# A change to a kernel

A Trainium2 kernel in raw Bass. Each change is traced through the code before it is run; then its result is given, and at the end why.

## The inputs

The reference program's inputs, by name, type and shape:

~~~text
x: float32 [4, 512, 256]
ctx_1024: float32 [4, 1024, 256]
mask_BxSxS2_bf1: bool [4, 512, 1024]
L0_xattn_w_sim: float32 [768]
L0_xattn_b_sim: float32 [1]
L0_xattn_W_qv: float32 [1024, 256]
L0_xattn_b_qv: float32 [256]
L0_ffn_gate_w: float32 [12, 256]
L0_ffn_expert_bias: float32 [12]
L0_ffn_w1: float32 [8, 512, 256]
L0_ffn_w2: float32 [8, 256, 512]
L1_xattn_Wq: float32 [256, 256]
L1_xattn_Wkv: float32 [256, 512]
L1_xattn_Wo: float32 [256, 256]
L1_ffn_Wg: float32 [256, 8]
L1_ffn_alpha: float32 [8]
L1_ffn_ln_w: float32 [8, 256]
L1_ffn_ln_b: float32 [8, 256]
L1_ffn_fc1_w: float32 [8, 256, 1024]
L1_ffn_fc1_b: float32 [8, 1024]
L1_ffn_fc2_w: float32 [8, 1024, 256]
L1_ffn_fc2_b: float32 [8, 256]
~~~

## The kernel

This version passes the check below. Parts that the changes do not touch are left out, as marked.

~~~python
from contextlib import ExitStack
import numpy as np
import concourse.bass as bass
from concourse import mybir
F32 = mybir.dt.float32
BF16 = mybir.dt.bfloat16
I32 = mybir.dt.int32
U8 = mybir.dt.uint8
ALU = mybir.AluOpType
ACT = mybir.ActivationFunctionType
AX = mybir.AxisListType
ds = bass.ds
P = 128
B, S, D = 4, 512, 256
M = 1024
T = B * S // P
TB = S // P
KD = D // P
JC = M // P
H, HD = 4, 64
E = 8
NB = (2 * T * P - E) // P + E
# ... lines 23 to 28 stand in the diff
C_BEFORE = C_ONES + P
C_ROW = C_BEFORE + P
# ... lines 31 to 52 left out
def apart(m, eng):
    eng.sem_inc(m.s_apart[eng is m.nc.vector], 1)
class Mem:
    pass
def load_phase(nc, m, dram):
    s_in = m.s_const
    with nc.Block() as block:
        @block.sync
        def _(sp):
            sp.dma_start(m.x[:], dram["x"].rearrange("(t p) d -> p t d", p=P)).then_inc(s_in, 16)
# ... lines 63 to 72 stand in the diff
                nc.vector.bn_stats(m.bn[:, ds(g, 1), :].rearrange("p a s -> p (a s)"),
                                   m.x[:, ds(g, 1), :].rearrange("p a d -> p (a d)")).then_inc(s_st, 1)
            dve.wait_ge(s_st, T)
            mean_e, m2_e, mean_o, m2_o = (m.bn[:, :, k] for k in (1, 2, 4, 5))
            nc.vector.tensor_tensor(m.mean2[:], mean_e, mean_o, ALU.add).then_inc(s_v, 1)
            nc.vector.tensor_tensor(m.diff[:], mean_e, mean_o, ALU.subtract).then_inc(s_v, 1)
            nc.vector.tensor_tensor(m.m2[:], m2_e, m2_o, ALU.add).then_inc(s_v, 1)
            dve.wait_ge(s_v, 3)
            nc.vector.tensor_scalar(m.mean[:], m.mean2[:], 0.5, None, ALU.mult).then_inc(s_v, 1)
            nc.vector.scalar_tensor_tensor(m.dd[:], m.diff[:], 0.25, m.diff[:], ALU.mult, ALU.mult).then_inc(s_v, 1)
            dve.wait_ge(s_v, 5)
            nc.vector.scalar_tensor_tensor(m.var[:], m.m2[:], 1.0 / D, m.dd[:], ALU.mult, ALU.add).then_inc(s_v, 1)
            dve.wait_ge(s_sq, 1)
            nc.vector.reciprocal(m.rstd[:], m.std[:]).then_inc(s_v, 1)
        @block.scalar
        def _(act):
            act.wait_ge(s_v, 6)
            nc.scalar.activation(m.std[:], m.var[:], ACT.Sqrt, bias=m.const[:, C_EPS:C_EPS + 1]).then_inc(s_sq, 1)
def normalise(nc, m, out, g):
    return nc.vector.tensor_scalar(out, m.x[:, ds(g, 1), :].rearrange("p a d -> p (a d)"),
# ... lines 93 to 98 stand in the diff
        enc_t = [sb(f"enc_t{q}", [P, KD, S]) for q in range(2)]
        u_t = [sb(f"u_t{q}", [P, KD, S]) for q in range(2)]
        ctx_t = [sb(f"ctx_t{q}", [P, KD, M]) for q in range(2)]
        ctx_n = [sb(f"ctx_n{q}", [P, JC, D]) for q in range(2)]
        prob = [sb(f"prob{q}", [P, M]) for q in range(2)]
# ... lines 104 to 111 left out
        nmax = sb("nmax", [P, T])
        rsum = sb("rsum", [P, T])
        rinv = sb("rinv", [P, T])
# ... lines 115 to 123 left out
        sc = [ps(f"sc{q}", [P, M]) for q in range(2)]
        tp = [ps(f"tp{q}", [P, S]) for q in range(2)]
        av = [ps(f"av{q}", [P, S]) for q in range(2)]
        small, proj = sc[0], sc[1]
        ident = m.const[:, C_IDENT:C_IDENT + P]
        ones = m.const[:, C_ONES:C_ONES + P]
        names = ("w_in enc_ready enc_tp enc_t_ready u_t_ready ctx_free qk_done max_done "
# ... lines 131 to 139 stand in the diff
                sp.dma_start(wsim[:], dram["w_sim"]).then_inc(s["w_in"], 16)
                sp.dma_start(bsim[:], dram["b_sim"].partition_broadcast(P)).then_inc(s["w_in"], 16)
                sp.dma_start(wqv[:], dram["W_qv"].rearrange("(c p) d -> p c d", p=P)).then_inc(s["w_in"], 16)
                sp.dma_start(bqv[:], dram["b_qv"].partition_broadcast(P)).then_inc(s["w_in"], 16)
                for b in range(B):
                    if b >= 2:
                        sp.wait_ge(s["av_done"], KD * (b - 1))
                    sp.dma_start(ctx_t[b % 2][:], dram["ctx_t"][:, b * M:(b + 1) * M]
                                 .rearrange("(k p) j -> p k j", p=P)).then_inc(ctx_t_in[b % 2], 16)
                    sp.dma_start(ctx_n[b % 2][:], dram["ctx"][b * M:(b + 1) * M, :]
                                 .rearrange("(j p) d -> p j d", p=P)).then_inc(ctx_n_in[b % 2], 16)
# ... lines 151 to 153 left out
            @block.tensor
            def _(pe):
                pe.wait_ge(s["w_in"], 64)
                with pe.Fori(0, B // 2) as pair:
                    for q in range(2):
# ... lines 159 to 167 left out
                        pe.wait_ge(ctx_t_in[q], pair * 16 + 16)
                        pe.wait_ge(s["u_t_ready"], b * KD + KD)
                        pe.wait_ge(s["enc_t_ready"], b * KD + KD)
                        def scores(t):
                            pe.wait_ge(s["exp_done"], g0 + t + 1)
                            if t == 1:
                                pe.wait_ge(s["upd_ready"], b + 1)
                            for half in range(2):
                                for k in range(KD):
                                    mm = nc.tensor.matmul(sc[t % 2][:, half * 512:(half + 1) * 512],
                                                          u_t[q][:, k, t * P:(t + 1) * P],
                                                          ctx_t[q][:, k, half * 512:(half + 1) * 512],
                                                          start=(k == 0), stop=(k == KD - 1))
                            mm.then_inc(s["qk_done"], 1)
                        def turn(t):
                            pe.wait_ge(s["prob_ready"], g0 + t + 1)
                            pe.wait_ge(s["ev_lo"], g0 + t + 1)
                            for j in range(JC // 2):
                                mm = nc.tensor.transpose(tp[0][:, j * P:(j + 1) * P],
                                                         prob[t % 2][:, j * P:(j + 1) * P], ident)
                            mm.then_inc(s["tp_lo"], 1)
                            pe.wait_ge(s["ev_hi"], g0 + t + 2)
                            for j in range(JC // 2):
                                mm = nc.tensor.transpose(tp[1][:, j * P:(j + 1) * P],
                                                         prob[t % 2][:, 512 + j * P:512 + (j + 1) * P], ident)
                            mm.then_inc(s["tp_hi"], 1)
# ... lines 194 to 197 left out
                        pe.wait_ge(s["exp_done"], g0 + TB + 1)
# ... lines 199 to 205 left out
                        nc.tensor.transpose(small[0:1, 8:8 + P], mrow[:], ident).then_inc(s["mrow_tp"], 1)
                        pe.wait_ge(ctx_n_in[q], pair * 16 + 16)
                        pe.wait_ge(s["ev_lo"], g0 + TB + 1)
                        pe.wait_ge(s["ev_hi"], g0 + TB + 2)
# ... lines 210 to 238 left out
            def _(act):
                act.sem_inc(s["exp_done"], 2)
                act.sem_inc(s["ev_lo"], 1)
                act.sem_inc(s["hq_a"], 1)
                with act.Fori(0, B // 2) as pair:
                    for q in range(2):
# ... lines 245 to 248 left out
                        for t in range(TB):
# ... lines 250 to 252 left out
                            nc.scalar.activation(prob[t % 2][:], sc[t % 2][:], ACT.Exp, bias=nmax[:, ds(g, 1)],
                                                 accum_out=rsum[:, ds(g, 1)]).then_inc(s["exp_done"], 1)
# ... lines 255 to 263 left out
                        nc.scalar.activation(bexp[:], mtot[:], ACT.Exp, bias=ngmax[:],
                                             accum_out=bsum[:]).then_inc(s["bexp_ready"], 1)
# ... lines 266 to 268 left out
            def _(dve):
                dve.sem_inc(s["ev_hi"], 2)
                dve.sem_inc(s["hq_d"], 1)
                dve.sem_inc(s["upd_ready"], 1)
                dve.sem_inc(s["x_ready"], 1)
                dve.wait_ge(s["w_in"], 64)
                with dve.Fori(0, B // 2) as pair:
                    for q in range(2):
# ... lines 277 to 283 left out
                        def maximum(t):
                            dve.wait_ge(s["qk_done"], g0 + t + 1)
                            nc.vector.tensor_reduce(nmax[:, ds(g0 + t, 1)], sc[t % 2][:], AX.X, ALU.max,
                                                    negate=True).then_inc(s["max_done"], 1)
                        def scale(t):
                            dve.wait_ge(s["exp_done"], g0 + t + 3)
                            nc.vector.reciprocal(rinv[:, ds(g0 + t, 1)], rsum[:, ds(g0 + t, 1)]).then_inc(s["inv_done"], 1)
                            dve.wait_ge(s["inv_done"], g0 + t + 1)
                            nc.vector.tensor_scalar(prob[t % 2][:], prob[t % 2][:], rinv[:, ds(g0 + t, 1)], None,
                                                    ALU.mult).then_inc(s["prob_ready"], 1)
                        def evict(t):
                            dve.wait_ge(s["tp_hi"], g0 + t + 1)
                            nc.vector.tensor_copy(prob_t[:, JC // 2:JC, t * P:(t + 1) * P],
                                                  tp[1][:].rearrange("p (j i) -> p j i", i=P)).then_inc(s["ev_hi"], 1)
# ... lines 298 to 327 left out
                        for half in range(2):
# ... lines 329 to 340 left out
                            nc.vector.tensor_tensor(m.x[:, ds(g0 + 2 * half, 2), :], m.x[:, ds(g0 + 2 * half, 2), :],
                                                    upd[:, h2, :], ALU.add).then_inc(s["x_ready"], 1)
            @block.gpsimd
            def _(pool):
                with pool.Fori(0, B // 2) as pair:
                    for q in range(2):
                        b = pair * 2 + q
                        pool.wait_ge(s["hq_a"], b + 2)
                        pool.wait_ge(s["hq_d"], b + 2)
# ... lines 350 to 355 stand in the diff
        xn_t = sb("xn_t", [P, KD, S])
        ctx_t = [sb(f"ctx_t{q}", [P, KD, M]) for q in range(2)]
        mask = [sb(f"mask{q}", [P, TB, M], U8) for q in range(2)]
        mfin = sb("mfin", [P, TB, M], BF16)
        minf = sb("minf", [P, TB, M], BF16)
# ... lines 361 to 377 stand in the diff
        proj = sc[1]
        ident = m.const[:, C_IDENT:C_IDENT + P]
# ... lines 380 to 388 stand in the diff
                sp.dma_start(wq[:], dram["Wq"].rearrange("(k p) d -> p k d", p=P)).then_inc(s["w_in"], 16)
                sp.dma_start(wkv[:], dram["Wkv"].rearrange("(k p) d -> p k d", p=P)).then_inc(s["w_in"], 16)
                sp.dma_start(wo[:], dram["Wo"].rearrange("(k p) d -> p k d", p=P)).then_inc(s["w_in"], 16)
                for b in range(B):
# ... lines 393 to 396 left out
                    sp.dma_start(ctx_t[b % 2][:], dram["ctx_t"][:, b * M:(b + 1) * M]
                                 .rearrange("(k p) j -> p k j", p=P)).then_inc(ctx_t_in[b % 2], 16)
                    sp.dma_start(mask[b % 2][:], dram["mask"][b * S:(b + 1) * S, :]
                                 .rearrange("(t p) j -> p t j", p=P)).then_inc(mask_in[b % 2], 16)
                for e in range(E):
                    sp.dma_start(m.w2_1[:, e, :, :], dram["w2_1"][e].rearrange("(c p) d -> p c d", p=P)).then_inc(m.s_w2, 16)
            @block.gpsimd
            def _(pool):
                pool.sem_inc(s["minf_ready"], 1)
                with pool.Fori(0, B // 2) as pair:
                    for q in range(2):
                        b = pair * 2 + q
                        pool.wait_ge(mask_in[q], pair * 16 + 16)
# ... lines 410 to 415 left out
                        nc.gpsimd.tensor_scalar(minf[:], mfin[:], 10.0, 1.0, ALU.mult, ALU.mult).then_inc(s["minf_ready"], 1)
            @block.tensor
            def _(pe):
                pe.wait_ge(s["w_in"], 48)
                with pe.Fori(0, B // 2) as pair:
                    for q in range(2):
                        b, g0 = pair * 2 + q, pair * (2 * TB) + q * TB
                        u0 = pair * (2 * UB) + q * UB
# ... lines 424 to 429 left out
                        pe.wait_ge(ctx_t_in[q], pair * 16 + 16)
                        pe.wait_ge(s["exp_done"], u0 + 2)
# ... lines 432 to 446 left out
                        for c in range(2):
                            pe.wait_ge(s["k_ready"], b * KD + KD)
                            for j in range(JC // 2):
                                for k in range(KD):
                                    jj = c * (JC // 2) + j
                                    mm = nc.tensor.matmul(sc[c][:, j * D:(j + 1) * D], ctx_t[q][:, k, jj * P:(jj + 1) * P],
# ... lines 453 to 455 left out
                        def scores(u):
                            h, t = divmod(u, TB)
                            rows = slice((h % 2) * HD, (h % 2 + 1) * HD)
                            if u == 0:
                                pe.wait_ge(s["v_a"], b + 1)
                            elif u == 1:
                                pe.wait_ge(s["v_d"], b + 1)
                            else:
                                pe.wait_ge(s["max_done"], u0 + u - 1)
                            for half in range(2):
                                hs = slice(half * 512, (half + 1) * 512)
                                mm = nc.tensor.matmul(sc[t % 2][:, hs], q_t[rows, h // 2, t * P:(t + 1) * P],
                                                      k_t[rows, h // 2, hs], start=True, stop=True)
                            mm.then_inc(s["qk_done"], 1)
                        def turn(u):
                            pe.wait_ge(s["prob_ready"], u0 + u + 1)
# ... lines 472 to 483 stand in the diff
                            pe.wait_ge(s["ev_hi"], u0 + (h + 1) * TB + 2)
                            rows = slice((h % 2) * HD, (h % 2 + 1) * HD)
                            for j in range(JC):
# ... lines 487 to 500 stand in the diff
                                mm = nc.tensor.matmul(proj[:, t * D:(t + 1) * D], att_t[:, k, t * P:(t + 1) * P], wo[:, k, :],
# ... lines 502 to 504 left out
            @block.scalar
            def _(act):
                act.sem_inc(s["exp_done"], 2)
                act.sem_inc(s["ev_lo"], 1)
                act.sem_inc(s["att_ready"], 2)
                with act.Fori(0, B // 2) as pair:
                    for q in range(2):
                        b = pair * 2 + q
                        u0 = pair * (2 * UB) + q * UB
# ... lines 514 to 516 left out
                        nc.scalar.activation(k_t[:, 0, :], sc[0][:], ACT.Copy).then_inc(s["k_ready"], 1)
                        for c in range(KD):
                            act.wait_ge(s["q_done"], b * KD + c + 1)
                            nc.scalar.activation(q_t[:, c, :], av[c][:], ACT.Copy,
                                                 scale=float(HD) ** -0.5).then_inc(s["q_ready"], 1)
# ... lines 522 to 538 stand in the diff
                        nc.scalar.activation(att_t[:, 1, :], av[1][:], ACT.Copy).then_inc(s["att_ready"], 1)
            @block.vector
            def _(dve):
                dve.sem_inc(s["ev_hi"], 2)
                dve.sem_inc(s["x_ready"], 2)
                with dve.Fori(0, B // 2) as pair:
                    for q in range(2):
                        b, g0 = pair * 2 + q, pair * (2 * TB) + q * TB
                        u0 = pair * (2 * UB) + q * UB
# ... lines 548 to 552 left out
                        nc.vector.tensor_copy(k_t[:, 1, :], sc[1][:]).then_inc(s["k_ready"], 1)
                        dve.wait_ge(s["kv_done"], b * 4 + 4)
# ... lines 555 to 571 stand in the diff
                            nc.vector.tensor_scalar(prob[w][:], prob[w][:], rinv[:, w:w + 1], None, ALU.mult).then_inc(s["prob_ready"], 1)
                        def evict(u):
                            t = u % TB
# ... lines 575 to 588 stand in the diff
                            nc.vector.tensor_tensor(xs, xs, proj[:, half * 2 * D:(half + 1) * 2 * D]
                                                    .rearrange("p (t d) -> p t d", d=D), ALU.add).then_inc(s["x_ready"], 1)
def experts(nc, m, dram, layer):
    first = layer == 0
    ne = 12 if first else E
    F = 512 if first else 1024
    FC = F // P
# ... lines 596 to 601 stand in the diff
        ones = m.const[:, C_ONES:C_ONES + P]
        before = m.const[:, C_BEFORE:C_BEFORE + P]
        gate_slot = sb("gate_slot", [P, NBX])
        row_slot = sb("row_slot", [P, NBX], I32)
        expert_of = sb("expert_of", [1, NBX], I32)
# ... lines 607 to 638 left out
        pos_i = [sr(f"pos_i{k}", [P, T], I32) for k in range(2)]
        lane_i = [sr(f"lane_i{k}", [P, T], I32) for k in range(2)]
        lane = [sr(f"lane{k}", [P, T]) for k in range(2)]
        blk_i = [sr(f"blk_i{k}", [P, T], I32) for k in range(2)]
# ... lines 643 to 651 left out
        alpha = sr("alpha", [P, E])
        xn_all = sr("xn_all", [P, T, D])
# ... lines 654 to 659 stand in the diff
        hid = sb("hid", [P, F])
        hid_t = sb("hid_t", [P, FC, P])
# ... lines 662 to 664 left out
        yps = ps("yps", [P, 512])
# ... lines 666 to 675 stand in the diff
                sp.dma_start(gw[:], dram["gate_0" if first else "gate_1"].rearrange("(k p) e -> p k e", p=P)).then_inc(s["w_in"], 16)
                if first:
                    sp.dma_start(ebias[:], dram["ebias"].partition_broadcast(P)).then_inc(s["w_in"], 16)
                else:
                    sp.dma_start(alpha[:], dram["alpha"].partition_broadcast(P)).then_inc(s["w_in"], 16)
                    sp.dma_start(b1[:], dram["b1"]).then_inc(s["bias_in"], 16)
                    sp.dma_start(b2[:], dram["b2"].partition_broadcast(P)).then_inc(s["bias_in"], 16)
                    sp.dma_start(ln_w[:], dram["ln_w"]).then_inc(s["bias_in"], 16)
                    sp.dma_start(ln_b[:], dram["ln_b"]).then_inc(s["bias_in"], 16)
# ... lines 685 to 687 left out
                sp.dma_start(dram["rows"][0:T * P, :].rearrange("(t p) d -> p t d", p=P), xn_all[:]).then_inc(s["xn_out"], 16)
                sp.dma_start(dram["rows"][T * P:(T + 1) * P, :], xn_all[:, 0, :]).then_inc(s["xn_out"], 16)
                if first:
                    sp.wait_ge(s["route_ready"], 1)
                sp.dma_start(dram["acc"][0:T * P, :].rearrange("(t p) d -> p t d", p=P), m.x[:]).then_inc(s["xn_out"], 16)
                sp.dma_start(dram["acc"][T * P:(T + 1) * P, :], m.x[:, 0, :]).then_inc(s["xn_out"], 16)
                sp.wait_ge(s["xn_out"], 64)
            @block.tensor
# ... lines 696 to 721 left out
            def _(act):
                act.sem_inc(s["xn_kept"], 2)
# ... lines 724 to 732 left out
                nc.scalar.activation(e2[:], dlog[:], ACT.Exp).then_inc(s["exp_ready"], 1)
            @block.vector
            def _(dve):
                dve.sem_inc(s["logit_ready"], 2)
# ... lines 737 to 841 left out
                after(V.tensor_copy(row_slot[:], rowf[:]))
                dve.sem_inc(s["route_ready"], 1)
        with nc.Block() as block:
            @block.sync
            def _(sp):
                sp.wait_ge(s["added"], 16 * NB)
                src = dram["acc"][0:T * P, :]
                if first:
                    sp.dma_start(m.x[:], src.rearrange("(t p) d -> p t d", p=P)).then_inc(s["out_done"], 16)
                else:
                    sp.dma_start(dram["out"], src).then_inc(s["out_done"], 16)
                sp.wait_ge(s["out_done"], 16)
            @block.gpsimd
            def _(pool):
                def gather(n, q):
                    nc.gpsimd.tensor_copy(rows[q][:], row_slot[:, ds(n, 1)]).then_inc(s["rows_ready"], 1)
                    pool.wait_ge(s["rows_ready"], n + 1)
                    apart(m, pool)
# ... lines 860 to 877 stand in the diff
            def _(pe):
# ... lines 879 to 883 left out
                def expert(n):
                    return pe.value_load(expert_of[0:1, ds(n, 1)], min_val=0, max_val=E - 1)
                def turn_in(n, q, turn):
                    pe.wait_ge(gathered[q], turn * 16 + 16)
                    pe.wait_ge(s["xg_t_ready"], n + 1)
                    for k in range(KD):
                        mm = nc.tensor.transpose(tpx[0][:, k * P:(k + 1) * P], xg[q][:, k * P:(k + 1) * P], ident)
                    mm.then_inc(s["xg_tp"], 1)
                def up(n):
                    e = expert(n)
                    pe.wait_ge(s["xg_t_ready"], n + 2)
                    pe.wait_ge(s["hid_ready"], n + 1)
                    for c in range(F // 512):
                        for k in range(KD):
                            mm = nc.tensor.matmul(hps[:, c * 512:(c + 1) * 512], xg_t[:, k, :],
                                                  w1[:, ds(e, 1), k, c * 512:(c + 1) * 512].rearrange("p a f -> p (a f)"),
                                                  start=(k == 0), stop=(k == KD - 1))
                    mm.then_inc(s["up_done"], 1)
                def turn_hidden(n):
                    pe.wait_ge(s["hid_ready"], n + 2)
                    for half, done in enumerate(("hid_tp_lo", "hid_tp_hi")):
                        pe.wait_ge(s["hid_t_ready"], n * 2 + half + 1)
                        for c in range(FC // 2):
                            at = half * (FC // 2) + c
                            mm = nc.tensor.transpose(hps_t[half][:, c * P:(c + 1) * P], hid[:, at * P:(at + 1) * P], ident)
                        mm.then_inc(s[done], 1)
                def down(n):
                    e = expert(n)
                    pe.wait_ge(s["yb_ready" if not first else "y_ready"], n + 1)
                    for c in range(FC):
                        if c % (FC // 2) == 0:
                            pe.wait_ge(s["hid_t_ready"], n * 2 + c // (FC // 2) + 3)
                        mm = nc.tensor.matmul(yps[:, 0:D], hid_t[:, c, :], w2[:, ds(e, 1), c, :].rearrange("p a d -> p (a d)"),
                                              start=(c == 0), stop=(c == FC - 1))
                    mm.then_inc(s["down_done"], 1)
                turn_in(0, 0, 0)
                up(0)
                turn_in(1, 1, 0)
# ... lines 922 to 938 stand in the diff
                act.sem_inc(s["hid_t_ready"], 2)
                if not first:
                    act.wait_ge(s["bias_in"], 64)
                with act.Fori(0, NB) as n:
                    if not first:
                        e = act.value_load(expert_of[0:1, ds(n, 1)], min_val=0, max_val=E - 1)
                    for half in range(2):
                        src = hps_t[half][:, 0:F // 2].rearrange("p (c t) -> p c t", t=P)
                        c0 = half * (FC // 2)
                        if half == 0:
                            act.wait_ge(s["hid_tp_lo"], n + 1)
                        else:
                            act.wait_ge(s["hid_tp_hi"], n + 2)
                        if first:
                            op = nc.scalar.activation(hid_t[:, c0:c0 + FC // 2, :], src, ACT.Silu)
                        else:
                            for c in range(FC // 2):
                                op = nc.scalar.activation(hid_t[:, c0 + c, :], src[:, c, :], ACT.Gelu_apprx_tanh,
                                                          bias=b1[:, ds(e, 1), c0 + c])
                        op.then_inc(s["hid_t_ready"], 1)
            @block.vector
# ... lines 960 to 965 stand in the diff
                    return None if first else dve.value_load(expert_of[0:1, ds(n, 1)], min_val=0, max_val=E - 1)
                def take_in(n):
                    e = expert(n)
                    dve.wait_ge(s["xg_tp"], n + 1)
                    if first:
                        nc.vector.tensor_copy(xg_t[:], tpx[0][:, 0:D].rearrange("p (k t) -> p k t", k=KD)).then_inc(s["xg_t_ready"], 1)
                    else:
                        for k in range(KD):
                            op = nc.vector.tensor_scalar(xg_t[:, k, :], tpx[0][:, k * P:(k + 1) * P],
                                                         ln_w[:, ds(e, 1), k], ln_b[:, ds(e, 1), k], ALU.mult, ALU.add)
                        op.then_inc(s["xg_t_ready"], 1)
                def take_hidden(n):
                    dve.wait_ge(s["up_done"], n + 1)
                    dve.wait_ge(s["hid_tp_hi"], n + 1)
                    nc.vector.tensor_copy(hid[:], hps[:, 0:F]).then_inc(s["hid_ready"], 1)
# ... lines 981 to 986 stand in the diff
                    else:
                        dve.wait_ge(s["y_ready"], n + 1)
                        nc.vector.tensor_tensor(yb[:], yps[:, 0:D], b2[:, ds(e, 1), :].rearrange("p a d -> p (a d)"),
                                                ALU.add).then_inc(s["yb_ready"], 1)
                        dve.wait_ge(s["yb_ready"], n + 2)
                        nc.vector.tensor_scalar(y[q][:], yb[:], gate, None, ALU.mult).then_inc(s["y_ready"], 1)
                take_in(0)
                take_hidden(0)
                take_in(1)
# ... lines 996 to 1010 stand in the diff
    with ExitStack() as top:
        m.sem = lambda name: top.enter_context(nc.semaphore(name))
        sb = lambda n, s, d=F32: top.enter_context(nc.sbuf_tensor(n, s, d))
# ... lines 1014 to 1016 left out
        m.mean2, m.diff, m.m2, m.mean, m.dd, m.var, m.std, m.rstd = (
            sb(n, [P, T]) for n in "mean2 diff m2 mean dd var std rstd".split())
        m.nc = nc
        m.s_apart = [m.sem("apart_pool"), m.sem("apart_dve")]
        m.s_const = m.sem("const_in")
        m.s_w0 = m.sem("w0_in")
        m.s_w1 = m.sem("w1_in")
        m.s_w2 = m.sem("w2_in")
        load_phase(nc, m, dram)
        with ExitStack() as weights:
# ... lines 1027 to 1042 stand in the diff
    import concourse.bacc as bacc
    from concourse.bass_utils import run_bass_kernel_spmd
    arr = lambda a: np.ascontiguousarray(np.asarray(a))
    ctx = arr(ctx_1024).reshape(B * M, D)
    host = {
# ... lines 1048 to 1051 left out
        "mask": arr(mask_BxSxS2_bf1).reshape(B * S, M).view(np.uint8),
# ... lines 1053 to 1073 left out
    dram = {n: nc.dram_tensor(f"in_{n}", a.shape, mybir.dt.from_np(a.dtype), kind="ExternalInput").ap()
            for n, a in host.items()}
    dram["rows"] = nc.dram_tensor("rows", [(T + 1) * P, D], F32, kind="Internal").ap()
    dram["acc"] = nc.dram_tensor("acc", [(T + 1) * P, D], F32, kind="Internal").ap()
    dram["out"] = nc.dram_tensor("out_x", [B * S, D], F32, kind="ExternalOutput").ap()
# ... lines 1079 to 1081 left out
~~~

## The check

Each version is built for the chip and then run in the instruction-level simulator with its race detector on. The run must end, and the outputs must be finite and agree with the reference within bounds. A version can fail by a data race, a semaphore race, a deadlock, NaN or inf, wrong values, a read of memory that it has not written, or a refusal by the build. The simulator fills memory that was never written with NaN and refuses most reads of bytes that still belong to an earlier tile.

## Change 1, to the kernel above

~~~diff
--- before.py
+++ after.py
@@ -23,6 +23,7 @@
 NBX = NB + 1
 EPS = 1e-5
 BIG = 3e38
+PB = 4
 LANES = 3
 C_IDENT = 0
 C_ONES = C_IDENT + P
@@ -63,10 +64,8 @@
             sp.dma_start(m.const[:], dram["const"]).then_inc(s_in, 16)
             sp.wait_ge(s_in, 32)
 def layer_norm_stats(nc, m, tag):
-    s_st = m.sem(f"{tag}_bn_done")
-    s_v = m.sem(f"{tag}_stat_step")
-    s_sq = m.sem(f"{tag}_sqrt_done")
-    with nc.Block() as block:
+    with (nc.semaphore(f"{tag}_bn_done") as s_st, nc.semaphore(f"{tag}_stat_step") as s_v,
+          nc.semaphore(f"{tag}_sqrt_done") as s_sq, nc.Block() as block):
         @block.vector
         def _(dve):
             with dve.Fori(0, T) as g:
@@ -93,6 +92,7 @@
                                    m.mean[:, ds(g, 1)], m.rstd[:, ds(g, 1)], ALU.subtract, ALU.mult)
 def attention0(nc, m, dram):
     with ExitStack() as ctx:
+        sem = lambda n: nc.alloc_semaphore(name=n)
         sb = lambda n, s, d=F32: ctx.enter_context(nc.sbuf_tensor("a_" + n, s, d))
         ps = lambda n, s: ctx.enter_context(nc.psum_tensor("a_" + n, s, F32))
         enc = [sb(f"enc{q}", [P, TB, D]) for q in range(2)]
@@ -131,9 +131,9 @@
                  "exp_done inv_done prob_ready tp_lo tp_hi ev_lo ev_hi av_done hq_a hq_d prod_ready a_done "
                  "mtot_ready mrow_ready mrow_tp ngmax1_ready ngmax_bc ngmax_ready bexp_ready hc_done "
                  "binv_ready hc_ready wenc_ready proj_done upd_half upd_ready x_ready").split()
-        s = {n: m.sem("a_" + n) for n in names}
-        ctx_t_in = [m.sem(f"a_ctx_t_in{q}") for q in range(2)]
-        ctx_n_in = [m.sem(f"a_ctx_n_in{q}") for q in range(2)]
+        s = {n: sem("a_" + n) for n in names}
+        ctx_t_in = [sem(f"a_ctx_t_in{q}") for q in range(2)]
+        ctx_n_in = [sem(f"a_ctx_n_in{q}") for q in range(2)]
         with nc.Block() as block:
             @block.sync
             def _(sp):
@@ -350,6 +350,7 @@
                         nc.gpsimd.tensor_tensor(prod_t[:], enc_t[q][:], hq_t[:], ALU.mult).then_inc(s["prod_ready"], 1)
 def attention1(nc, m, dram):
     with ExitStack() as ctx:
+        sem = lambda n: nc.alloc_semaphore(name=n)
         sb = lambda n, s, d=F32: ctx.enter_context(nc.sbuf_tensor("c_" + n, s, d))
         ps = lambda n, s: ctx.enter_context(nc.psum_tensor("c_" + n, s, F32))
         xn = [sb(f"xn{q}", [P, TB, D]) for q in range(2)]
@@ -361,17 +362,17 @@
         q_t = sb("q_t", [P, KD, S])
         k_t = sb("k_t", [P, KD, M])
         v = sb("v", [P, JC, D])
-        prob = [sb(f"prob{q}", [P, M]) for q in range(2)]
+        prob = [sb(f"prob{q}", [P, M]) for q in range(PB)]
         prob_t = sb("prob_t", [P, JC, S])
         att_t = sb("att_t", [P, KD, S])
         wq = sb("wq", [P, KD, D])
         wkv = sb("wkv", [P, KD, 2 * D])
         wo = sb("wo", [P, KD, D])
         UB = H * TB
-        max_ = sb("max", [P, 2])
-        nmax = sb("nmax", [P, 2])
-        rsum = sb("rsum", [P, 2])
-        rinv = sb("rinv", [P, 2])
+        max_ = sb("max", [P, PB])
+        nmax = sb("nmax", [P, PB])
+        rsum = sb("rsum", [P, PB])
+        rinv = sb("rinv", [P, PB])
         sc = [ps(f"sc{q}", [P, M]) for q in range(2)]
         tp = [ps(f"tp{q}", [P, S]) for q in range(2)]
         av = [ps(f"av{q}", [P, S]) for q in range(2)]
@@ -380,9 +381,9 @@
         names = ("w_in mfin_ready minf_ready xn_ready xn_tp xn_ev_a xn_ev_d q_done q_ready "
                  "kv_done k_ready v_a v_d qk_done max_done nmax_ready exp_done inv_done prob_ready "
                  "tp_lo tp_hi ev_lo ev_hi av_done att_ready proj_done x_ready").split()
-        s = {n: m.sem("c_" + n) for n in names}
-        ctx_t_in = [m.sem(f"c_ctx_t_in{q}") for q in range(2)]
-        mask_in = [m.sem(f"c_mask_in{q}") for q in range(2)]
+        s = {n: sem("c_" + n) for n in names}
+        ctx_t_in = [sem(f"c_ctx_t_in{q}") for q in range(2)]
+        mask_in = [sem(f"c_mask_in{q}") for q in range(2)]
         with nc.Block() as block:
             @block.sync
             def _(sp):
@@ -472,12 +473,12 @@
                             pe.wait_ge(s["ev_lo"], u0 + u + 1)
                             for j in range(JC // 2):
                                 mm = nc.tensor.transpose(tp[0][:, j * P:(j + 1) * P],
-                                                         prob[u % 2][:, j * P:(j + 1) * P], ident)
+                                                         prob[u % PB][:, j * P:(j + 1) * P], ident)
                             mm.then_inc(s["tp_lo"], 1)
                             pe.wait_ge(s["ev_hi"], u0 + u + 2)
                             for j in range(JC // 2):
                                 mm = nc.tensor.transpose(tp[1][:, j * P:(j + 1) * P],
-                                                         prob[u % 2][:, 512 + j * P:512 + (j + 1) * P], ident)
+                                                         prob[u % PB][:, 512 + j * P:512 + (j + 1) * P], ident)
                             mm.then_inc(s["tp_hi"], 1)
                         def values(h):
                             pe.wait_ge(s["ev_lo"], u0 + (h + 1) * TB + 1)
@@ -487,14 +488,13 @@
                                 mm = nc.tensor.matmul(av[h // 2][rows, :], v[:, j, h * HD:(h + 1) * HD], prob_t[:, j, :],
                                                       start=(j == 0), stop=(j == JC - 1))
                             mm.then_inc(s["av_done"], 1)
-                        scores(0)
-                        for u in range(1, UB):
-                            scores(u)
-                            turn(u - 1)
-                            if u % TB == 0:
-                                values(u // TB - 1)
-                        turn(UB - 1)
-                        values(H - 1)
+                        for u in range(UB + 2):
+                            if u < UB:
+                                scores(u)
+                            if u >= 2:
+                                turn(u - 2)
+                            if u >= 2 and (u - 2) % TB == TB - 1:
+                                values((u - 2) // TB)
                         pe.wait_ge(s["att_ready"], b * KD + 2 * KD)
                         for t in range(TB):
                             for k in range(KD):
@@ -522,17 +522,18 @@
                         act.wait_ge(s["kv_done"], b * 4 + 3)
                         nc.scalar.activation(v[:, 0:JC // 2, :], sc[0][:].rearrange("p (j d) -> p j d", d=D),
                                              ACT.Copy).then_inc(s["v_a"], 1)
-                        for u in range(UB + 1):
+                        for u in range(UB + 2):
                             if u < UB:
+                                w = u % PB
                                 act.wait_ge(s["nmax_ready"], u0 + u + 1)
-                                nc.scalar.activation(prob[u % 2][:], prob[u % 2][:], ACT.Exp, bias=nmax[:, u % 2:u % 2 + 1],
-                                                     accum_out=rsum[:, u % 2:u % 2 + 1]).then_inc(s["exp_done"], 1)
-                            if u:
-                                t = (u - 1) % TB
-                                act.wait_ge(s["tp_lo"], u0 + u)
+                                nc.scalar.activation(prob[w][:], prob[w][:], ACT.Exp, bias=nmax[:, w:w + 1],
+                                                     accum_out=rsum[:, w:w + 1]).then_inc(s["exp_done"], 1)
+                            if u >= 2:
+                                t = (u - 2) % TB
+                                act.wait_ge(s["tp_lo"], u0 + u - 1)
                                 nc.scalar.activation(prob_t[:, 0:JC // 2, t * P:(t + 1) * P],
                                                      tp[0][:].rearrange("p (j i) -> p j i", i=P), ACT.Copy).then_inc(s["ev_lo"], 1)
-                            if u == UB // 2 + 2:
+                            if u == UB // 2 + 3:
                                 act.wait_ge(s["av_done"], b * H + 2)
                                 nc.scalar.activation(att_t[:, 0, :], av[0][:], ACT.Copy).then_inc(s["att_ready"], 1)
                         act.wait_ge(s["av_done"], b * H + 4)
@@ -555,17 +556,18 @@
                         nc.vector.tensor_copy(v[:, JC // 2:JC, :], sc[1][:].rearrange("p (j d) -> p j d", d=D)).then_inc(s["v_d"], 1)
                         dve.wait_ge(s["minf_ready"], b + 2)
                         def maximum(u):
-                            t, w = u % TB, u % 2
+                            t, w = u % TB, u % PB
                             dve.wait_ge(s["qk_done"], u0 + u + 1)
-                            dve.wait_ge(s["ev_hi"], u0 + u + 1)
+                            if u >= PB - 2:
+                                dve.wait_ge(s["ev_hi"], u0 + u + 3 - PB)
                             apart(m, dve)
-                            nc.vector.tensor_tensor_reduce(out=prob[w][:], in0=sc[w][:], in1=minf[:, t, :], scale=1.0,
+                            nc.vector.tensor_tensor_reduce(out=prob[w][:], in0=sc[u % 2][:], in1=minf[:, t, :], scale=1.0,
                                                            scalar=-BIG, op0=ALU.add, op1=ALU.max,
                                                            accum_out=max_[:, w:w + 1]).then_inc(s["max_done"], 1)
                             dve.wait_ge(s["max_done"], u0 + u + 1)
                             nc.vector.tensor_scalar(nmax[:, w:w + 1], max_[:, w:w + 1], -1.0, None, ALU.mult).then_inc(s["nmax_ready"], 1)
                         def scale(u):
-                            w = u % 2
+                            w = u % PB
                             dve.wait_ge(s["exp_done"], u0 + u + 3)
                             nc.vector.reciprocal(rinv[:, w:w + 1], rsum[:, w:w + 1]).then_inc(s["inv_done"], 1)
                             dve.wait_ge(s["inv_done"], u0 + u + 1)
@@ -575,14 +577,13 @@
                             dve.wait_ge(s["tp_hi"], u0 + u + 1)
                             nc.vector.tensor_copy(prob_t[:, JC // 2:JC, t * P:(t + 1) * P],
                                                   tp[1][:].rearrange("p (j i) -> p j i", i=P)).then_inc(s["ev_hi"], 1)
-                        maximum(0)
-                        for u in range(UB):
-                            if u >= 1:
-                                evict(u - 1)
-                            if u + 1 < UB:
-                                maximum(u + 1)
-                            scale(u)
-                        evict(UB - 1)
+                        for u in range(UB + 2):
+                            if u < UB:
+                                maximum(u)
+                            if 1 <= u <= UB:
+                                scale(u - 1)
+                            if u >= 2:
+                                evict(u - 2)
                         for half in range(2):
                             dve.wait_ge(s["proj_done"], b * 2 + half + 1)
                             xs = m.x[:, ds(g0 + 2 * half, 2), :]
@@ -596,6 +597,7 @@
     w1, w2 = (m.w1_0, m.w2_0) if first else (m.w1_1, m.w2_1)
     tag = "b_" if first else "d_"
     with ExitStack() as ctx:
+        sem = lambda n: nc.alloc_semaphore(name=n)
         sb = lambda n, s, d=F32: ctx.enter_context(nc.sbuf_tensor(tag + n, s, d))
         ps = lambda n, s: ctx.enter_context(nc.psum_tensor(tag + n, s, F32))
         ident = m.const[:, C_IDENT:C_IDENT + P]
@@ -654,6 +656,7 @@
         scratch.close()
         xg = [sb(f"xg{q}", [P, D]) for q in range(LANES)]
         rows = [sb(f"rows{q}", [P, 1], I32) for q in range(LANES)]
+        add_rows = [sb(f"add_rows{q}", [P, 1], I32) for q in range(LANES)]
         y = [sb(f"y{q}", [P, D]) for q in range(LANES)]
         yb = sb("yb", [P, D])
         xg_t = sb("xg_t", [P, KD, P])
@@ -666,10 +669,10 @@
         lps = [yps, ps("mps", [P, 512])]
         names = ("w_in xn_ready xn_tp xn_t_ready logit_done logit_ready xn_kept step tot_ready exp_ready "
                  "lane_ready val_ready lane_used map_done route_ready xn_out "
-                 "bias_in rows_ready xg_tp xg_t_ready up_done hid_ready hid_tp_lo hid_tp_hi "
-                 "hid_t_ready down_done yb_ready y_ready added out_done").split()
-        s = {n: m.sem(tag + n) for n in names}
-        gathered = [m.sem(f"{tag}gathered{q}") for q in range(LANES)]
+                 "bias_in rows_ready add_rows_ready xg_tp xg_t_ready up_done hid_ready hid_tp_lo hid_tp_hi "
+                 "hid_t_ready down_done yb_ready y_ready y_free added out_done").split()
+        s = {n: sem(tag + n) for n in names}
+        gathered = [sem(f"{tag}gathered{q}") for q in range(LANES)]
         with nc.Block() as block:
             @block.sync
             def _(sp):
@@ -860,18 +863,28 @@
                     nc.gpsimd.indirect_dma_start(out=xg[q][:], out_offset=None, in_=dram["rows"],
                                                  in_offset=bass.IndirectOffsetOnAxis(ap=rows[q][:], axis=0)).then_inc(gathered[q], 16)
                 def add(n, q):
+                    nc.gpsimd.tensor_copy(add_rows[q][:], row_slot[:, ds(n, 1)]).then_inc(s["add_rows_ready"], 1)
+                    pool.wait_ge(s["add_rows_ready"], n + 1)
                     pool.wait_ge(s["y_ready"], n + 2)
-                    apart(m, pool)
-                    nc.gpsimd.indirect_dma_start(out=dram["acc"], out_offset=bass.IndirectOffsetOnAxis(ap=rows[q][:], axis=0),
+                    if q:
+                        pool.wait_ge(s["added"], n * 16)
+                        pool.sem_inc(s["y_free"], 1)
+                    else:
+                        apart(m, pool)
+                    nc.gpsimd.indirect_dma_start(out=dram["acc"], out_offset=bass.IndirectOffsetOnAxis(ap=add_rows[q][:], axis=0),
                                                  in_=y[q][:], in_offset=None, compute_op=ALU.add).then_inc(s["added"], 16)
-                    pool.wait_ge(s["added"], n * 16 + 16)
+                    if q == LANES - 1:
+                        pool.wait_ge(s["added"], n * 16 + 16)
+                        pool.sem_inc(s["y_free"], 1)
                 for q in range(LANES):
                     gather(q, q)
                 with pool.Fori(0, NB // LANES - 1) as i:
                     for q in range(LANES):
                         n = i * LANES + q
+                        pool.wait_ge(s["xg_tp"], n + 1)
+                        pool.wait_ge(gathered[q], i * 16 + 16)
+                        gather(n + LANES, q)
                         add(n, q)
-                        gather(n + LANES, q)
                 for q in range(LANES):
                     add(NB - LANES + q, q)
             @block.tensor
@@ -922,17 +935,17 @@
                 with pe.Fori(0, NB // LANES - 1) as i:
                     for q in range(LANES):
                         n = i * LANES + q
+                        turn_hidden(n)
                         up(n + 1)
                         turn_in(n + 2, (q + 2) % LANES, i + (q + 2) // LANES)
-                        turn_hidden(n)
                         down(n)
                 for q in range(LANES):
                     n = NB - LANES + q
+                    turn_hidden(n)
                     if q + 1 < LANES:
                         up(n + 1)
                     if q + 2 < LANES:
                         turn_in(n + 2, q + 2, NB // LANES - 1)
-                    turn_hidden(n)
                     down(n)
             @block.scalar
             def _(act):
@@ -960,6 +973,7 @@
             def _(dve):
                 for credit in ("xg_t_ready", "hid_ready", "hid_tp_hi", "yb_ready", "y_ready"):
                     dve.sem_inc(s[credit], 1)
+                dve.sem_inc(s["y_free"], LANES)
                 if not first:
                     dve.wait_ge(s["bias_in"], 64)
                 def expert(n):
@@ -981,6 +995,7 @@
                 def result(n, q):
                     e = expert(n)
                     dve.wait_ge(s["down_done"], n + 1)
+                    dve.wait_ge(s["y_free"], n + 1)
                     gate = gate_slot[:, ds(n, 1)]
                     if first:
                         nc.vector.tensor_scalar(y[q][:], yps[:, 0:D], gate, None, ALU.mult).then_inc(s["y_ready"], 1)
@@ -996,15 +1011,15 @@
                 with dve.Fori(0, NB // LANES - 1) as i:
                     for q in range(LANES):
                         n = i * LANES + q
+                        take_hidden(n + 1)
                         take_in(n + 2)
-                        take_hidden(n + 1)
                         result(n, q)
                 for q in range(LANES):
                     n = NB - LANES + q
+                    if q + 1 < LANES:
+                        take_hidden(n + 1)
                     if q + 2 < LANES:
                         take_in(n + 2)
-                    if q + 1 < LANES:
-                        take_hidden(n + 1)
                     result(n, q)
 def build(nc, dram):
     m = Mem()
@@ -1027,16 +1042,20 @@
             m.w1_0 = weights.enter_context(nc.sbuf_tensor("w1_0", [P, E, KD, 512], F32))
             m.w2_0 = weights.enter_context(nc.sbuf_tensor("w2_0", [P, E, 4, D], F32))
             layer_norm_stats(nc, m, "n0")
-            attention0(nc, m, dram)
+            with nc.cleanup_on_exit():
+                attention0(nc, m, dram)
             layer_norm_stats(nc, m, "n1")
-            experts(nc, m, dram, 0)
+            with nc.cleanup_on_exit():
+                experts(nc, m, dram, 0)
         with ExitStack() as weights:
             m.w2_1 = weights.enter_context(nc.sbuf_tensor("w2_1", [P, E, 8, D], F32))
             layer_norm_stats(nc, m, "n2")
-            attention1(nc, m, dram)
+            with nc.cleanup_on_exit():
+                attention1(nc, m, dram)
             layer_norm_stats(nc, m, "n3")
             m.w1_1 = weights.enter_context(nc.sbuf_tensor("w1_1", [P, E, KD, 1024], F32))
-            experts(nc, m, dram, 1)
+            with nc.cleanup_on_exit():
+                experts(nc, m, dram, 1)
 def kernel(x, ctx_1024, mask_BxSxS2_bf1, L0_xattn_w_sim, L0_xattn_b_sim, L0_xattn_W_qv, L0_xattn_b_qv,
            L0_ffn_gate_w, L0_ffn_expert_bias, L0_ffn_w1, L0_ffn_w2, L1_xattn_Wq, L1_xattn_Wkv, L1_xattn_Wo,
            L1_ffn_Wg, L1_ffn_alpha, L1_ffn_ln_w, L1_ffn_ln_b, L1_ffn_fc1_w, L1_ffn_fc1_b, L1_ffn_fc2_w, L1_ffn_fc2_b):
~~~

### Trace

1. Hunks in order.
   - `PB = 4` is added.
   - `layer_norm_stats` takes scoped semaphores.
   - attention0, attention1 and experts take semaphores from `nc.alloc_semaphore`, and `build` wraps them in `nc.cleanup_on_exit()`.
   - attention1: `prob`, `max_`, `nmax`, `rsum`, `rinv` get 4 slots. PE, ACT and DVE run `range(UB + 2)` with transposes two units behind scores. The `ev_hi` wait in `maximum` is loosened, and the av[0] copy moves to u = 11.
   - experts: new `add_rows`, `add_rows_ready` and `y_free`; Pool gathers before it adds; `added` waits move; PE puts `turn_hidden(n)` first; DVE puts `take_hidden(n + 1)` before `take_in(n + 2)`.

2. Semaphore scopes. The names stay distinct (a_, b_, c_, d_). `m.s_w2`, `m.s_apart` and the weight semaphores remain on `m.sem`, outside the cleanups, so the w2_1 DMAs begun in attention1 do not increment a cleaned semaphore. The `ctx_t_in`, `added`, `out_done` and `xn_out` DMAs have printed waits, and so do the `w_in` DMAs of attention0 and attention1. How the builder resets a released semaphore is not printed, and the Trainium skill does not say; no verdict rests there.

3. Space in attention1, KiB per partition: x 16, w2_1 64, xn 8, xn_t 4, ctx_t 16, mask 8, mfin 8, minf 8, q_t 4, k_t 8, v 8, prob 16, prob_t 16, att_t 4, weights 8. That is 196, plus const and statistics of a few KiB. The Trainium skill's SBUF page gives about 208 KiB usable, so 8 KiB of growth leaves more than 5. PSUM stays 4 + 2 + 2 = 8 banks.

4. Is prob[w] overwritten too early? `maximum(u)` waits `ev_hi >= u0 + u + 3 - PB` = u0 + u - 1. With 2 credits, evict(v) brings ev_hi to u0 + v + 3, so the wait means evict(u-4).
   - u=4: evict(0), which itself waited `tp_hi >= u0 + 1`; both transposes of prob[0] precede that, tp_lo being earlier on the in-order PE.
   - u=15: evict(11), again slot 3.
   - u=0 and 1 have no wait, but the previous batch's evict(15) precedes them on DVE and waited for tp_hi = u0.
   Slot reuse is closed.

5. Small columns. exp(u-4) reads nmax[w]; `scale(u-4)` waited `exp_done >= u0 + u - 1` before DVE reached maximum(u). rsum[w] is read by the reciprocal in scale(u-4), and scale's `prob_ready` passes through PE, `tp_hi` and evict(u-4) before maximum(u) raises nmax_ready for the next exp. rinv is rewritten after its own `inv_done` and in the same chain. These hold.

6. Score banks. TB is 4, so sc[t % 2] and sc[u % 2] are the same tensor. scores(u) waits `max_done >= u0 + u - 1`, which is maximum(u-2), the last reader. u=0 and u=1 wait v_a and v_d. proj = sc[1] comes after turn(15), whose prob_ready followed maximum(15). No bank is written under a read.

7. Do the three pipelines deadlock? PE trip u: scores(u), turn(u-2). DVE: maximum(u), scale(u-1), evict(u-2). ACT: exp(u), copy of u-2.
   - u=2: scores(2) needs maximum(0); turn(0) needs scale(0), DVE trip 1, which needs exp(0); evict(0) needs turn(0).
   - u=9: turn(7), then values(1), which needs copies of unit 7 from ACT and DVE trips 9. Those need only scores(9), exp(8) and turn(7), all ahead of values(1).
   - u=16 and 17 issue turn(14), turn(15), values(3).
   ACT's `tp_lo >= u0 + u - 1` is exactly turn(u-2). At u=11 it waits `av_done >= b * H + 2`, reached at PE trip 9. No cycle.

8. prob_t and tp. values(h) is issued before turn(4h+4), and copies of that unit wait for its tp_lo or tp_hi. The Trainium skill's TensorE page states that matmuls complete in program order, so values(h) has finished reading. turn(u) waits ev_lo for unit u-1 and `ev_hi >= u0 + u + 2`, which is evict(u-1). The single tp pair is safe.

9. Experts counts: NB = 4088 // 128 + 8 = 39 = 13 × 3. Pool loop i = 0..11 issues gathers 3..38, and the tail adds 36..38. In gather(n+3), `xg_tp >= n + 1` frees xg[q], and `gathered[q] >= i * 16 + 16` means DMA n has finished with rows[q]. PE's last turn_in(38, 2, 12) needs 208 on gathered[2], 13 gathers. PE's wait precedes xg_tp and therefore the next increment.

10. add_rows: Pool writes it with tensor_copy from row_slot, built in the earlier block, and waits `add_rows_ready >= n + 1` before the DMA. Slot q was last read by add(n-3). At n=3, add(2) ended with `added >= 48`, so add(0) is complete. All operands are SBUF or DRAM, which Pool may touch.

11. Can two accumulating DMAs overlap in `acc`? q=0 follows the previous q=2, which waited `added >= n * 16 + 16`. q=1 and q=2 wait `added >= n * 16`. So 0, 16, 32, 48 are passed with one DMA in flight. The Trainium skill's DMA page warns that accumulating DMAs over the same bytes lose updates and that DMAs sharing a semaphore can fill one another's count; both need overlap, and there is none. Gathers read `rows`, a different tensor.

12. y reuse. `y_free` starts at 3. Pool adds one at q=1 (add 3i landed), one at q=2 (add 3i+1 landed), and one after q=2's own wait. result(3) needs 4: add(0). result(4) needs 5: add(1). result(5) needs 6: add(2). result(38) needs 39 = 3 + 36: add(35). DVE gives the credit itself before its waits, and Pool's increments are in order.

13. Experts deadlock check at n=1: turn_hidden(1) needs take_hidden(1), DVE trip 0; up(2) needs take_in(2), trip 0; turn_in(3) needs gather(3), issued before add(0); down(1) needs result(0). DVE trip 1: take_hidden(2) needs up(2) and turn_hidden(1); take_in(3); result(1). At n=3, result(3) needs y_free 4, raised in add(1) after result(1). The tail runs the same order.

14. Moved accesses. take_in(n+2) rewrites xg_t after take_hidden(n+1) saw `up_done >= n + 2`. up(n+1) rewrites hps after `hid_ready >= n + 2`. ACT rewrites hid_t after turn_hidden(n), which follows down(n-1) on PE. hid is rewritten after `hid_tp_hi >= n + 2` for n+1.

15. No fault is found on printed lines. The riskiest new access is `maximum` writing prob[u % PB], closed by `dve.wait_ge(s["ev_hi"], u0 + u + 3 - PB)`; next is y reuse, closed by `dve.wait_ge(s["y_free"], n + 1)`. What remains is the semaphore release. The forecast is a pass.

Verdict before the run: it passes the check (chance of passing: 80 in 100).

### Result

The version passed the check.

## Why change 1 passed

A near version failed with a data race:

~~~text
RaceCondition: Single-core race (core 0)
WRITE(b_y2) without proper synchronization with prior op READ(b_y2) that updates b_added to 576, but this WRITE only waited on b_added >= 560. The prior op is SDMA packets on SWDGE queue 0 (qPoolDynamic) engines 0,1,2,3,4,5,6,7,8,9,10,11,12,13,14,15 (#74 on engine 0).
Prior Instruction I-1534 :  PL DMACopy out=[dt.float32@acc_set:[[256, 2176], [1, 256]]] in=[dt.float32@b_y2_set:[[256, 128], [1, 256]], dt.int32@b_add_rows2_set:[[1, 128], [1, 1]], R[Pool_last_index_1532]] queue=qPoolDynamic mode=Copy oob_is_err=True cce_op=AluOpType.add single_packet=False ant_dge_precooked=False  update:S[b_added]+=16
[cut]
~~~

From that version to this one (the hunks that bear on the fault; 7 others are left out):

~~~diff
--- before.py
+++ after.py
@@ -670,7 +671,7 @@
                  "lane_ready val_ready lane_used map_done route_ready xn_out "
                  "bias_in rows_ready add_rows_ready xg_tp xg_t_ready up_done hid_ready hid_tp_lo hid_tp_hi "
-                 "hid_t_ready down_done yb_ready y_ready added out_done").split()
-        s = {n: m.sem(tag + n) for n in names}
-        gathered = [m.sem(f"{tag}gathered{q}") for q in range(LANES)]
+                 "hid_t_ready down_done yb_ready y_ready y_free added out_done").split()
+        s = {n: sem(tag + n) for n in names}
+        gathered = [sem(f"{tag}gathered{q}") for q in range(LANES)]
         with nc.Block() as block:
             @block.sync
@@ -868,9 +869,12 @@
                     if q:
                         pool.wait_ge(s["added"], n * 16)
-                    apart(m, pool)
+                        pool.sem_inc(s["y_free"], 1)
+                    else:
+                        apart(m, pool)
                     nc.gpsimd.indirect_dma_start(out=dram["acc"], out_offset=bass.IndirectOffsetOnAxis(ap=add_rows[q][:], axis=0),
                                                  in_=y[q][:], in_offset=None, compute_op=ALU.add).then_inc(s["added"], 16)
                     if q == LANES - 1:
                         pool.wait_ge(s["added"], n * 16 + 16)
+                        pool.sem_inc(s["y_free"], 1)
                 for q in range(LANES):
                     gather(q, q)
@@ -970,4 +974,5 @@
                 for credit in ("xg_t_ready", "hid_ready", "hid_tp_hi", "yb_ready", "y_ready"):
                     dve.sem_inc(s[credit], 1)
+                dve.sem_inc(s["y_free"], LANES)
                 if not first:
                     dve.wait_ge(s["bias_in"], 64)
@@ -991,4 +996,5 @@
                     e = expert(n)
                     dve.wait_ge(s["down_done"], n + 1)
+                    dve.wait_ge(s["y_free"], n + 1)
                     gate = gate_slot[:, ds(n, 1)]
                     if first:
~~~

The easiest place to break is reuse of `y[2]` at the end of experts. `gather(n + LANES, q)` now precedes `add(n, q)`, so the arrival of rows for block n+3 no longer shows that add(n) has finished reading `y[q]`. The original kernel waited `added` at n * 16 + 16 inside every add, before the next gather.

The near version's message names add 35's DMA: 576 = 36 × 16, reading `b_y2`. The racing write is likely result(38), because the cut message does not name it. The 560 is 35 × 16, add(34), which stands before gather(38) on the same queue; crediting it through that gather is likely. gather(38) precedes add(35), and result(38) waited only for `down_done`. Inside the loop, result(n) follows `take_in(n + 2)`, whose gather comes after add(n-3). The last result has no such later gather.

Here `dve.wait_ge(s["y_free"], n + 1)` asks 39 for result(38). Three credits plus three increments in each of 12 trips make 39, and the last follows `pool.wait_ge(s["added"], n * 16 + 16)` with 576. The rule comes from the code and the message, with the DMA page: where no later gather supplies the order, the completion count shows that the transfer is over. The near version's effect on a chip was not run.

The trace in hindsight. The forecast was right. Step 12 decided it: it counts `y_free` to 39 for result(38) and ties that value to add(35), the very pair the near version's message points to. Step 2 left the semaphore release to an unprinted builder, and step 3 took const and statistics from left-out lines as "a few KiB". The pass settles both for the check: the build found space, and the releases raised no semaphore race. Step 15 ranked the `prob` slots above `y` reuse, while the near version broke at `y`.

To carry over. When a gather is moved ahead of the DMA that drains a buffer, check what still tells the buffer's next writer that the DMA completed, and check the last trips separately, where no later gather supplies that order.
